# A change to a kernel

A Trainium2 kernel in Tile for eight cores. Each change is traced through the code before it is run; then its result is given, and at the end why.

## The inputs

From the reference program:

~~~python
kernel_name = 'mk_xattn_seq_d2_seqx_r8_ee323d'
~~~

The reference program's inputs, by name, type and shape, before any split over the cores:

~~~text
x: bfloat16 [16, 56, 128]
ctx_768: bfloat16 [16, 1500, 96]
L0_xattn_w_qkv: bfloat16 [128, 384]
L0_xattn_b_qkv: bfloat16 [384]
L0_xattn_w_so: bfloat16 [128, 128]
L0_xattn_b_so: bfloat16 [128]
L0_xattn_w_q: bfloat16 [128, 128]
L0_xattn_b_q: bfloat16 [128]
L0_xattn_w_k: bfloat16 [96, 128]
L0_xattn_b_k: bfloat16 [128]
L0_xattn_w_v: bfloat16 [96, 128]
L0_xattn_b_v: bfloat16 [128]
L0_xattn_w_co: bfloat16 [128, 128]
L0_xattn_b_co: bfloat16 [128]
L0_xattn_w1: bfloat16 [128, 512]
L0_xattn_b1: bfloat16 [512]
L0_xattn_w2: bfloat16 [512, 512]
L0_xattn_b2: bfloat16 [512]
L0_xattn_w3: bfloat16 [512, 128]
L0_xattn_b3: bfloat16 [128]
L0_xattn_ln_g: bfloat16 [128]
L0_xattn_ln_b: bfloat16 [128]
L1_xattn_Wq: bfloat16 [128, 1024]
L1_xattn_Wk: bfloat16 [96, 1024]
L1_xattn_Wv: bfloat16 [96, 1024]
L1_xattn_Wo: bfloat16 [1024, 128]
L1_xattn_bo: bfloat16 [128]
L1_xattn_gamma: bfloat16 [128]
L1_xattn_beta: bfloat16 [128]
~~~

## The kernel

This version passes the check below.

~~~python
import numpy as np
import concourse.bass as bass
import concourse.tile as tile
from concourse import mybir
from concourse.masks import make_identity
BF = mybir.dt.bfloat16
F32 = mybir.dt.float32
ALU = mybir.AluOpType
AX = mybir.AxisListType
ACT = mybir.ActivationFunctionType
ET = mybir.EngineType
NT, TK = 12, 125
NQ = 56
EPS = 1e-5
SUM_MIN, SUM_MAX = 1e-25, 1e34
SHIFT1 = 30.0
ALL = slice(0, 128)
def input_shard_spec():
    return {
        "x": (("core_a", "core_b", "hbm"), None, None),
        "ctx_768": (("core_a", "core_b", "hbm"), None, None),
    }
class K:
    pass
def load_all(tc, ins, pool, k):
    nc = tc.nc
    g = lambda n: ins["L0_xattn_" + n]
    h = lambda n: ins["L1_xattn_" + n]
    def t(name, shape, dt=BF):
        tt = pool.tile(shape, dt, name=name)
        setattr(k, name, tt)
        return tt
    def col(v):
        return v[:].rearrange("(p o) -> p o", o=1)
    def bc(v):
        return v[:].rearrange("(o n) -> o n", o=1).to_broadcast((128, 128))
    sp, ac, gp = nc.sync, nc.scalar, nc.gpsimd
    t("xt", [128, 128])
    nc.vector.memset(k.xt[:], 0.0)
    t("junk", [128, 256])
    nc.vector.memset(k.junk[:], 0.0)
    t("ident", [128, 128])
    make_identity(nc, k.ident[:])
    t("wqkv", [128, 384])
    ac.dma_start(out=k.wqkv[:], in_=g("w_qkv")[:])
    for b in range(2):
        sp.dma_start(out=k.xt[64 * b:64 * b + NQ, :], in_=ins["x"][b])
    m = np.zeros((128, 12), np.float32)
    for p in range(128):
        m[p, (p // 8) % 4] = 1.0 / np.sqrt(8.0)
        m[p, 4 + (p // 8) % 8] = 1.0 / np.sqrt(8.0)
    mtab = nc.inline_tensor(m, name="mask_tab")
    t("masks", [128, 12], F32)
    sp.dma_start(out=k.masks[:], in_=mtab[:])
    t("bqkv", [128, 3])
    sp.dma_start(out=k.bqkv[:], in_=g("b_qkv")[:].rearrange("(c p) -> p c", p=128))
    t("ctx", [TK, 2, NT, 97])
    nc.vector.memset(k.ctx[:, :, :, 96:97], 1.0)
    def ldctx(b, eng):
        eng.dma_start(out=k.ctx[:, b, :, 0:96], in_=ins["ctx_768"][b].rearrange("(p t) c -> p t c", t=NT))
    ldctx(0, sp)
    t("wk", [96, 128])
    sp.dma_start(out=k.wk[:], in_=g("w_k")[:])
    t("cols", [128, 7])
    cs = [g("ln_g"), g("ln_b"), g("b_q"), g("b_k"), g("b_v"), h("gamma"), h("beta")]
    order = [3, 0, 1, 2, 4, 5, 6]
    sp.dma_start(out=k.cols[:, 3:4], in_=col(cs[3]))
    t("wv", [96, 128])
    sp.dma_start(out=k.wv[:], in_=g("w_v")[:])
    t("wso", [128, 128])
    sp.dma_start(out=k.wso[:], in_=g("w_so")[:])
    for i in order[1:4]:
        sp.dma_start(out=k.cols[:, i:i + 1], in_=col(cs[i]))
    t("wq", [128, 128])
    sp.dma_start(out=k.wq[:], in_=g("w_q")[:])
    t("bso_bc", [128, 128])
    gp.dma_start(out=k.bso_bc[:], in_=bc(g("b_so")))
    for n, v in (("lng_bc", g("ln_g")), ("lnb_bc", g("ln_b")), ("bco_bc", g("b_co"))):
        t(n, [128, 128])
        gp.dma_start(out=getattr(k, n)[:], in_=bc(v))
    t("Wq", [128, 1024])
    sp.dma_start(out=k.Wq[:], in_=h("Wq")[:])
    t("Wk", [96, 1024])
    sp.dma_start(out=k.Wk[:], in_=h("Wk")[:])
    ldctx(1, sp)
    t("wco", [128, 128])
    sp.dma_start(out=k.wco[:], in_=g("w_co")[:])
    for i in order[4:]:
        sp.dma_start(out=k.cols[:, i:i + 1], in_=col(cs[i]))
    t("w1", [128, 512])
    sp.dma_start(out=k.w1[:], in_=g("w1")[:])
    t("b12", [128, 2, 4])
    sp.dma_start(out=k.b12[:, 0, :], in_=g("b1")[:].rearrange("(p c) -> p c", c=4))
    sp.dma_start(out=k.b12[:, 1, :], in_=g("b2")[:].rearrange("(p c) -> p c", c=4))
    t("w2", [128, 4, 512])
    sp.dma_start(out=k.w2[:], in_=g("w2")[:].rearrange("(p c) n -> p c n", c=4))
    t("w3", [128, 4, 128])
    sp.dma_start(out=k.w3[:], in_=g("w3")[:].rearrange("(p c) n -> p c n", c=4))
    t("Wv", [96, 1024])
    sp.dma_start(out=k.Wv[:], in_=h("Wv")[:])
    t("Wo", [64, 16, 128])
    sp.dma_start(out=k.Wo[:], in_=h("Wo")[:].rearrange("(h d) n -> d h n", d=64))
    for n, v in (("b3_bc", g("b3")), ("bo_bc", h("bo"))):
        t(n, [128, 128])
        sp.dma_start(out=getattr(k, n)[:], in_=bc(v))
def init(tc, pool, k):
    nc = tc.nc
    gp, dv = nc.gpsimd, nc.vector
    def z(eng, name, shape, dt=BF, val=0.0):
        tt = pool.tile(shape, dt, name=name)
        setattr(k, name, tt)
        eng.memset(tt[:], val)
        return tt
    z(dv, "va", [128, 16, 18])
    for b in range(2):
        dv.memset(k.va[64 * b:64 * b + NQ, :, 9 * b + 8:9 * b + 9], 1.0)
    z(dv, "saT", [128, 2, 64])
    z(dv, "half", [128, 1], F32, -0.5)
    z(dv, "one", [128, 1], F32, 1.0)
    for b in range(2):
        tt = pool.tile([97, 896], BF, name="qp%d" % b)
        setattr(k, "qp%d" % b, tt)
        gp.memset(tt[96:97, :], -SHIFT1)
    k.flag = pool.tile([1, 1], mybir.dt.int32, name="flag")
    z(dv, "recs", [128, 64], F32, 1.0)
    z(dv, "qb0", [128, 16, NQ])
    z(dv, "qb1", [128, 16, NQ])
    k.mine = pool.tile([128, 128], BF, name="mine")
    k.vx = pool.tile([TK, 2, NT, 8, 17], BF, name="vx")
    gp.memset(k.vx[:, 0, :, :, 16:17], 1.0)
    k.P0 = []
    for i in range(4):
        tt = pool.tile([128, 16, 64], BF, name="P0_%d" % i)
        gp.memset(tt[:, :, NQ:64], 1.0)
        k.P0.append(tt)
    k.P1 = [pool.tile([128, 896], BF, name="P1_%d" % i) for i in range(4)]
    gp.memset(k.vx[:, 1, :, :, 16:17], 1.0)
    for b in range(2):
        z(gp, "TT%d" % b, [128, 2, 128])
        z(gp, "n2_%d" % b, [128, 128])
        z(gp, "x2T%d" % b, [128, 128])
        z(gp, "n4_%d" % b, [128, 128])
        z(gp, "h2T%d" % b, [128, 4, 128])
def init_mask(tc, pool, k):
    k.mask56 = pool.tile([128, 8, NQ], BF, name="mask56")
    tc.nc.vector.tensor_copy(out=k.mask56[:], in_=k.masks[:, 4:12].unsqueeze(2).to_broadcast((128, 8, NQ)))
def init_late(tc, pool, k):
    nc = tc.nc
    gp, dv = nc.gpsimd, nc.vector
    k.par = pool.tile([128, 2], F32, name="par")
    mv = k.masks[:, 4:12].rearrange("p (c a) -> p a c", a=2)
    for i in range(2):
        dv.tensor_reduce(out=k.par[:, i:i + 1], in_=mv[:, i:i + 1, :], axis=AX.XY, op=ALU.add)
    dv.tensor_scalar(out=k.par[:], in0=k.par[:], scalar1=float(np.sqrt(8.0)), scalar2=None, op0=ALU.mult)
    k.wcop = pool.tile([128, 2, 128], BF, name="wcop")
    for par in range(2):
        gp.tensor_scalar(out=k.wcop[:, par, :], in0=k.wco[:], scalar1=k.par[:, par:par + 1], scalar2=None,
                         op0=ALU.mult)
    st = pool.tile([128, 6], F32, name="lnb_st")
    dv.bn_stats(out=st[:], in_=k.lnb_bc[:])
    k.lnb_mv = pool.tile([128, 2], F32, name="lnb_mv")
    dv.bn_aggr(out=k.lnb_mv[:], in_=st[:])
    k.lnb_c = pool.tile([128, 128], F32, name="lnb_c")
    gp.tensor_scalar(out=k.lnb_c[:], in0=k.lnb_bc[:], scalar1=k.lnb_mv[:, 0:1], scalar2=2.0 / 128,
                     op0=ALU.subtract, op1=ALU.mult)
    k.lnb_ve = pool.tile([128, 1], F32, name="lnb_ve")
    gp.tensor_scalar(out=k.lnb_ve[:], in0=k.lnb_mv[:, 1:2], scalar1=EPS, scalar2=None, op0=ALU.add)
    k.UT = pool.tile([96, 16, 2, 64], BF, name="UT")
    gp.memset(k.UT[:, :, :, NQ:64], 0.0)
    k.x3b = pool.tile([128, 128], F32, name="x3b")
    gp.memset(k.x3b[:], 0.0)
def moments(tc, P, src, sl, nm):
    nc = tc.nc
    st = P.w.tile([128, 6], F32, name="st" + nm)
    nc.vector.bn_stats(out=st[sl, :], in_=src)
    mv = P.w.tile([128, 2], F32, name="mv" + nm)
    nc.vector.bn_aggr(out=mv[sl, :], in_=st[sl, :])
    return mv
def stats(tc, P, k, src, sl, nm):
    nc = tc.nc
    mv = moments(tc, P, src, sl, nm)
    ve = P.w.tile([128, 1], F32, name="ve" + nm)
    nc.gpsimd.tensor_scalar(out=ve[sl, :], in0=mv[sl, 1:2], scalar1=EPS, scalar2=None, op0=ALU.add)
    rs = P.w.tile([128, 1], F32, name="rs" + nm)
    nc.gpsimd.tensor_tensor(out=rs[sl, :], in0=ve[sl, :], in1=k.half[sl, :], op=ALU.pow)
    return mv, rs
def normed(tc, dst, src, mv, rs, sl):
    tc.nc.vector.tensor_scalar(out=dst[sl, :], in0=src, scalar1=mv[sl, 0:1], scalar2=rs[sl, 0:1],
                               op0=ALU.subtract, op1=ALU.mult)
def evac(nc, act, out, in_):
    if act:
        nc.scalar.copy(out=out, in_=in_)
    else:
        nc.vector.tensor_copy(out=out, in_=in_)
def bank(P, where, dt=F32):
    n = 512 if dt == F32 else 1024
    if where == "s":
        t = P.sc.tile([128, 2, n], dt, name="scps")
        return t[:, 0, :]
    if where == "m":
        return P.m.tile([128, n], dt, name="mps")[:]
    return P.acc.tile([128, n], dt, name="accps" + where)[:]
def prep_ctxT(tc, P, k, b, where, act):
    nc = tc.nc
    for t0 in (0, 6):
        ps = bank(P, where[t0 // 6], BF)
        for i in range(6):
            nc.tensor.transpose(out=ps[0:97, i * 128:i * 128 + TK], in_=k.ctx[:, b, t0 + i, :],
                                identity=k.ident[0:TK, 0:TK])
        evac(nc, act, k.ctxT[:, b, t0:t0 + 6, :],
             ps[0:97, 0:768].rearrange("p (t x) -> p t x", x=128)[:, :, 0:TK])
        yield
def prep_k(tc, P, k, b, where, act):
    nc = tc.nc
    for i in range(3):
        ps = bank(P, where[i])
        nc.tensor.matmul(out=ps[:, 0:500], lhsT=k.wk[:],
                         rhs=k.ctxT[0:96, b, 4 * i:4 * i + 4, :].rearrange("p t n -> p (t n)"), start=True, stop=True)
        dst = k.kcT[:, b, 4 * i:4 * i + 4, :].rearrange("p t n -> p (t n)")
        if act:
            nc.scalar.activation(out=dst, in_=ps[:, 0:500], func=ACT.Identity, bias=k.cols32[:, 0:1])
        else:
            nc.vector.tensor_scalar(out=dst, in0=ps[:, 0:500], scalar1=k.cols[:, 3:4], scalar2=None, op0=ALU.add)
        yield
def prep_v(tc, P, k, b, where, act):
    nc = tc.nc
    for i in range(3):
        ps = bank(P, where[i])
        for j in range(4):
            nc.tensor.matmul(out=ps[0:TK, j * 128:(j + 1) * 128], lhsT=k.ctxT[0:96, b, 4 * i + j, :], rhs=k.wv[:],
                             start=(j == 0), stop=True, skip_group_check=True)
        evac(nc, act[i], k.vx[:, b, 4 * i:4 * i + 4, :, 0:16],
             ps[0:TK, :].rearrange("p (t c e) -> p t c e", t=4, c=8))
        yield
def prep_G1(tc, P, k, pool):
    nc = tc.nc
    WqT = pool.tile([128, 8, 128], BF, name="WqT")
    WkT = pool.tile([128, 8, 96], BF, name="WkT")
    ps = bank(P, "1", BF)
    for j in range(8):
        nc.tensor.transpose(out=ps[:, j * 128:(j + 1) * 128], in_=k.Wq[:, j * 128:(j + 1) * 128], identity=k.ident[:])
    nc.scalar.copy(out=WqT[:].rearrange("p j n -> p (j n)"), in_=ps[:])
    yield
    ps = bank(P, "1", BF)
    for j in range(8):
        nc.tensor.transpose(out=ps[:, j * 128:j * 128 + 96], in_=k.Wk[:, j * 128:(j + 1) * 128],
                            identity=k.ident[0:96, 0:96])
    nc.scalar.copy(out=WkT[:], in_=ps[:].rearrange("p (j n) -> p j n", n=128)[:, :, 0:96])
    yield
    k.G1 = pool.tile([128, 2, 8, 96], BF, name="G1")
    for half in range(2):
        pp = [bank(P, "m") for _ in range(2)]
        for jj in range(4):
            j = half * 4 + jj
            for par in range(2):
                nc.tensor.matmul(out=pp[par][:, jj * 96:(jj + 1) * 96], lhsT=WqT[64 * par:64 * par + 64, j, :],
                                 rhs=WkT[64 * par:64 * par + 64, j, :], start=(jj == 0), stop=True,
                                 skip_group_check=True)
        for par in range(2):
            nc.vector.tensor_copy(out=k.G1[:, par, half * 4:half * 4 + 4, :].rearrange("p j n -> p (j n)"),
                                  in_=pp[par][:, 0:384])
        yield
def warm(tc, P, k, n, where="m"):
    ps = bank(P, where)
    for _ in range(n):
        tc.nc.tensor.matmul(out=ps[:, 0:256], lhsT=k.junk[:, 0:128], rhs=k.junk[:], start=True, stop=True)
def prep_M1(tc, P, k, pool):
    nc = tc.nc
    WvT = pool.tile([64, 16, 96], BF, name="WvT")
    for half in range(2):
        ps = P.m.tile([128, 1024], BF, name="mps")
        for hh in range(8):
            h = half * 8 + hh
            nc.tensor.transpose(out=ps[0:64, hh * 128:hh * 128 + 96], in_=k.Wv[:, h * 64:(h + 1) * 64],
                                identity=k.ident[0:96, 0:96])
        nc.scalar.copy(out=WvT[:, half * 8:half * 8 + 8, :],
                       in_=ps[0:64, :].rearrange("p (j n) -> p j n", n=128)[:, :, 0:96])
        yield
    k.M1 = pool.tile([96, 16, 128], BF, name="M1")
    for q in range(4):
        ps = P.m.tile([128, 512], F32, name="mps")
        for hh in range(4):
            h = q * 4 + hh
            nc.tensor.matmul(out=ps[0:96, hh * 128:(hh + 1) * 128], lhsT=WvT[:, h, :], rhs=k.Wo[:, h, :],
                             start=(hh == 0), stop=True, skip_group_check=True)
        nc.scalar.mul(out=k.M1[:, q * 4:q * 4 + 4, :].rearrange("p j n -> p (j n)"), in_=ps[0:96, :], mul=0.125)
        yield
def self_attn(tc, P, k, truemax, bg, first):
    nc = tc.nc
    w, sc, mp = P.w, P.sc, P.m
    def step(site):
        for f in bg.get(site, ()):
            f()
    ps = mp.tile([128, 1024], BF, name="mps")
    nc.tensor.transpose(out=ps[:, 0:128], in_=k.xt[:], identity=k.ident[:])
    step("x")
    xT = w.tile([128, 128], BF, name="xT")
    nc.vector.tensor_copy(out=xT[:], in_=ps[:, 0:128])
    pq = mp.tile([128, 512], F32, name="mps")
    for i in range(2):
        nc.tensor.matmul(out=pq[:, i * 128:(i + 1) * 128], lhsT=k.wqkv[:, i * 128:(i + 1) * 128], rhs=xT[:],
                         start=(i == 0), stop=True, skip_group_check=True)
    pv = mp.tile([128, 512], F32, name="mps")
    nc.tensor.matmul(out=pv[:, 0:128], lhsT=xT[:], rhs=k.wqkv[:, 256:384], start=True, stop=True)
    step("qkv")
    kT = w.tile([128, 128], BF, name="kT")
    nc.vector.tensor_scalar(out=kT[:], in0=pq[:, 128:256], scalar1=k.bqkv[:, 1:2], scalar2=None, op0=ALU.add)
    qbd = w.tile([128, 2, 4, NQ], BF, name="qbd")
    for b in range(2):
        nc.vector.scalar_tensor_tensor(
            out=qbd[:, b], in0=pq[:, 64 * b:64 * b + NQ].unsqueeze(1).to_broadcast((128, 4, NQ)),
            scalar=k.bqkv[:, 0:1], in1=k.masks[:, 0:4].unsqueeze(2).to_broadcast((128, 4, NQ)), op0=ALU.add,
            op1=ALU.mult)
    if first:
        k.first_cols()
        init_mask(tc, k.pool, k)
    for b in range(2):
        rows = slice(64 * b, 64 * b + NQ)
        nc.vector.tensor_copy(out=k.va[rows, :, 9 * b:9 * b + 8],
                              in_=pv[rows, 0:128].rearrange("p (h d) -> p h d", d=8))
    Pe = w.tile([128, 4, 4, NQ], BF, name="Pe")
    if not truemax:
        for gp in range(2):
            s = sc.tile([128, 2, 512], F32, name="scps")
            for gi in range(2):
                g = gp * 2 + gi
                r = slice(32 * g, 32 * g + 32)
                for b in range(2):
                    nc.tensor.matmul(
                        out=s[64 * b:64 * b + 64, gi, 0:4 * NQ], lhsT=kT[r, 64 * b:64 * b + 64],
                        rhs=qbd[r, b].rearrange("p j q -> p (j q)"), start=True, stop=True)
            nc.scalar.activation(out=Pe[:, 2 * gp:2 * gp + 2, :, :].rearrange("p g j q -> p g (j q)"),
                                 in_=s[:, :, 0:4 * NQ], func=ACT.Exp)
    else:
        nc.vector.memset(Pe[:], 0.0)
        qz = w.tile([128, 2, 4, 64], BF, name="qz")
        nc.vector.memset(qz[:], 0.0)
        nc.vector.tensor_copy(out=qz[:, :, :, 0:NQ], in_=qbd[:])
        for gp in range(2):
            s = sc.tile([128, 2, 512], F32, name="scps")
            for gi in range(2):
                g = gp * 2 + gi
                r = slice(32 * g, 32 * g + 32)
                for b in range(2):
                    for j in range(4):
                        nc.tensor.matmul(out=s[64 * b:64 * b + 64, gi, j * NQ:(j + 1) * NQ],
                                         lhsT=qz[r, b, j, :], rhs=kT[r, 64 * b:64 * b + NQ],
                                         start=(j == 0), stop=True, skip_group_check=True)
            sv = s[:, :, 0:4 * NQ].rearrange("p g (j q) -> p g j q", j=4)
            mx = w.tile([128, 2, 4], F32, name="samx")
            nc.vector.tensor_reduce(out=mx[:], in_=sv, axis=AX.X, op=ALU.max)
            sd = w.tile([128, 2, 4, NQ], F32, name="sasd")
            nc.vector.tensor_tensor(out=sd[:], in0=sv, in1=mx[:].unsqueeze(3).to_broadcast((128, 2, 4, NQ)),
                                    op=ALU.subtract)
            pn = w.tile([128, 2, 4, NQ], BF, name="sapn")
            nc.scalar.activation(out=pn[:], in_=sd[:], func=ACT.Exp)
            pt = mp.tile([128, 1024], BF, name="mps")
            for gi in range(2):
                for j in range(4):
                    for b in range(2):
                        rows = slice(64 * b, 64 * b + NQ)
                        c0 = (gi * 4 + j) * 64
                        nc.tensor.transpose(out=pt[rows, c0:c0 + NQ], in_=pn[rows, gi, j, :],
                                            identity=k.ident[rows, 64 * b:64 * b + NQ])
            for b in range(2):
                rows = slice(64 * b, 64 * b + NQ)
                nc.vector.tensor_copy(out=Pe[rows, 2 * gp:2 * gp + 2, :, :],
                                      in_=pt[rows, 0:512].rearrange("p (g j q) -> p g j q", g=2, j=4)[:, :, :, 0:NQ])
    step("S")
    po = mp.tile([128, 512], F32, name="mps")
    for hh in range(16):
        nc.tensor.matmul(out=po[0:NQ, hh * 18:(hh + 1) * 18], lhsT=Pe[:, hh // 4, hh % 4, :], rhs=k.va[:, hh, :],
                         start=(hh == 0), stop=True, skip_group_check=True)
    pov = po[0:NQ, 0:288].rearrange("p (h b e) -> p h b e", b=2, e=9)
    rec = k.recs[0:NQ, 0:32].rearrange("p (h b) -> p h b", b=2)
    nc.vector.reciprocal(out=rec, in_=pov[:, :, :, 8])
    sa = w.tile([NQ, 2, 16, 8], BF, name="sa")
    nc.vector.tensor_tensor(
        out=sa[:], in0=pov[:, :, :, 0:8].rearrange("p h b d -> p b h d"),
        in1=rec.rearrange("p h b -> p b h").unsqueeze(3).to_broadcast((NQ, 2, 16, 8)), op=ALU.mult)
    step("AV")
    ps = mp.tile([128, 1024], BF, name="mps")
    for b in range(2):
        nc.tensor.transpose(out=ps[:, 64 * b:64 * b + NQ], in_=sa[:, b, :, :].rearrange("p h d -> p (h d)"),
                            identity=k.ident[0:NQ, 0:NQ])
    nc.vector.tensor_scalar(out=k.saT[:, :, 0:NQ], in0=ps[:, 0:128].rearrange("p (b q) -> p b q", b=2)[:, :, 0:NQ],
                            scalar1=k.bqkv[:, 2:3], scalar2=None, op0=ALU.add)
    step("sa")
    po = mp.tile([128, 512], F32, name="mps")
    nc.tensor.matmul(out=po[:, 0:128], lhsT=k.ident[:], rhs=k.xt[:], start=True, stop=False)
    nc.tensor.matmul(out=po[:, 0:128], lhsT=k.ident[:], rhs=k.bso_bc[:], start=False, stop=False)
    nc.tensor.matmul(out=po[:, 0:128], lhsT=k.saT[:].rearrange("p b q -> p (b q)"), rhs=k.wso[:], start=False, stop=True)
    mv, rs = stats(tc, P, k, po[:, 0:128], ALL, "1")
    n1 = w.tile([128, 128], BF, name="n1")
    normed(tc, n1, po[:, 0:128], mv, rs, ALL)
    step("ln")
    ps = mp.tile([128, 1024], BF, name="mps")
    nc.tensor.transpose(out=ps[:, 0:128], in_=n1[:], identity=k.ident[:])
    x1T = w.tile([128, 128], BF, name="x1T")
    nc.vector.tensor_scalar(out=x1T[:], in0=ps[:, 0:128], scalar1=k.cols[:, 0:1], scalar2=k.cols[:, 1:2],
                            op0=ALU.mult, op1=ALU.add)
    step("x1T")
    pq = mp.tile([128, 512], F32, name="mps")
    nc.tensor.matmul(out=pq[:, 0:128], lhsT=k.wq[:], rhs=x1T[:], start=True, stop=True)
    qbs = [k.qb0, k.qb1]
    q0 = w.tile([128, 128], BF, name="q0")
    nc.vector.tensor_scalar(out=q0[:], in0=pq[:, 0:128], scalar1=k.cols[:, 2:3], scalar2=None, op0=ALU.add)
    def qblock(b):
        for hf in range(2):
            r = slice(64 * hf, 64 * hf + 64)
            nc.vector.tensor_tensor(out=qbs[b][r, 8 * hf:8 * hf + 8, :],
                                    in0=q0[r, 64 * b:64 * b + NQ].unsqueeze(1).to_broadcast((64, 8, NQ)),
                                    in1=k.mask56[r], op=ALU.mult)
    qblock(0)
    step("pq")
    return x1T, qbs, qblock
class Attend0:
    layer = 0
    def __init__(self, tc, P, k, b, qb):
        self.__dict__.update(locals())
    def S(self, t):
        nc, k, b = self.tc.nc, self.k, self.b
        s = self.P.sc.tile([128, 2, 512], F32, name="scps")
        qf = self.qb[:].rearrange("p h q -> p (h q)")
        for hf in range(2):
            nc.tensor.matmul(out=s[0:TK, hf, 0:448], lhsT=k.kcT[:, b, t, :], rhs=qf[:, 448 * hf:448 * hf + 448],
                             start=True, stop=True)
        pt = k.P0[t % 4]
        nc.scalar.activation(out=pt[0:TK, :, 0:NQ].rearrange("p (f h) q -> p f h q", f=2),
                             in_=s[0:TK, :, 0:448].rearrange("p f (h q) -> p f h q", q=NQ), func=ACT.Exp)
    def acc_tiles(self):
        self.acc = [self.P.acc.tile([128, 512], F32, name="accps%d" % i)
                    for i in (range(2) if self.layer else (self.b,))]
    def AV(self, t):
        if t == 0:
            self.acc_tiles()
        for c in range(8):
            self.av(t, c, self.k.P0[t % 4][:, 2 * c:2 * c + 2, :].rearrange("p h q -> p (h q)"))
    def av(self, t, c, lhsT):
        nc, k = self.tc.nc, self.k
        nc.tensor.matmul(out=self.acc[0][:, c * 17:(c + 1) * 17], lhsT=lhsT[0:TK, :], rhs=k.vx[:, self.b, t, c, :],
                         start=(t == 0 and c == 0), stop=(t == NT - 1), skip_group_check=True)
    def slow(self):
        nc, k, w, P, b = self.tc.nc, self.k, self.P.w, self.P, self.b
        qsh = w.tile([128, 16, 64], BF, name="qsh")
        nc.vector.memset(qsh[:], 0.0)
        nc.vector.tensor_copy(out=qsh[:, :, 0:NQ], in_=self.qb[:])
        self.acc_tiles()
        for c in range(8):
            slow_chunk(self, c, lambda c: qsh[:, 2 * c:2 * c + 2, :].rearrange("p h q -> p (h q)"), k.kcT, 128)
    def post(self):
        tc, P, k, b = self.tc, self.P, self.k, self.b
        nc = tc.nc
        w, mp = P.w, P.m
        sl = slice(64 * b, 64 * b + NQ)
        c0 = self.acc[0][:, 0:136].rearrange("p (c e) -> p c e", e=17)
        rec = k.recs[:, 32 + 8 * b:40 + 8 * b]
        nc.vector.reciprocal(out=rec, in_=c0[:, :, 16])
        U = w.tile([128, 8, 16], BF, name="U0")
        nc.vector.tensor_tensor(out=U[:], in0=c0[:, :, 0:16], in1=rec.unsqueeze(2).to_broadcast((128, 8, 16)),
                                op=ALU.mult)
        yield
        yield
        ps = mp.tile([128, 1024], BF, name="mps")
        nc.tensor.transpose(out=ps[:, 0:128], in_=U[:].rearrange("p c e -> p (c e)"), identity=k.ident[:])
        TT = getattr(k, "TT%d" % b)
        nc.vector.tensor_scalar(out=TT[:, :, 64 * b:64 * b + NQ],
                                in0=ps[:, 0:128].rearrange("p (a q) -> p a q", a=2)[:, :, 0:NQ],
                                scalar1=k.cols[:, 4:5], scalar2=None, op0=ALU.add)
        yield
        po = mp.tile([128, 512], F32, name="mps")
        nc.tensor.matmul(out=po[:, 0:128], lhsT=self.x1T[:], rhs=k.ident[:], start=True, stop=False)
        nc.tensor.matmul(out=po[:, 0:128], lhsT=k.ident[:], rhs=k.bco_bc[:], start=False, stop=False)
        for par in range(2):
            nc.tensor.matmul(out=po[:, 0:128], lhsT=TT[:, par, :], rhs=k.wcop[:, par, :], start=False,
                             stop=(par == 1))
        mv, rs = stats(tc, P, k, po[sl, 0:128], sl, "2")
        n2 = getattr(k, "n2_%d" % b)
        normed(tc, n2, po[sl, 0:128], mv, rs, sl)
        for _ in range(5):
            yield
        def tr(n, g, bb, dst):
            ps = mp.tile([128, 1024], BF, name="mps")
            nc.tensor.transpose(out=ps[:, 0:128], in_=n[:], identity=k.ident[:])
            nc.vector.tensor_scalar(out=dst, in0=ps[:, 64 * b:64 * b + NQ], scalar1=k.cols[:, g:g + 1],
                                    scalar2=k.cols[:, bb:bb + 1], op0=ALU.mult, op1=ALU.add)
        x2T = getattr(k, "x2T%d" % b)
        tr(n2, 0, 1, x2T[:, sl])
        yield
        w1v = k.w1[:].rearrange("p (n c) -> p c n", c=4)
        w2v = k.w2[:].rearrange("p a (n c) -> p a c n", c=4)
        def ff(li, mms):
            ph = mp.tile([128, 512], F32, name="mps")
            nc.tensor.matmul(out=ph[:, 0:4 * NQ].rearrange("p (c q) -> p c q", c=4), lhsT=k.ident[:],
                             rhs=k.b12[:, li, :].unsqueeze(2).to_broadcast((128, 4, NQ)), start=True, stop=False,
                             skip_group_check=True)
            for c in range(4):
                mms(ph[:, c * NQ:(c + 1) * NQ], c)
            return ph
        def m1(o, c):
            nc.tensor.matmul(out=o, lhsT=w1v[:, c, :], rhs=x2T[:, sl], start=False, stop=True, skip_group_check=True)
        ph = ff(0, m1)
        h1T = w.tile([128, 4, NQ], BF, name="h1T")
        nc.vector.tensor_scalar(out=h1T[:].rearrange("p c q -> p (c q)"), in0=ph[:, 0:4 * NQ], scalar1=0.0,
                                scalar2=None, op0=ALU.max)
        yield
        def m2(o, c):
            for kc in range(4):
                nc.tensor.matmul(out=o, lhsT=w2v[:, kc, c, :], rhs=h1T[:, kc, :], start=False, stop=(kc == 3),
                                 skip_group_check=True)
        ph = ff(1, m2)
        h2T = getattr(k, "h2T%d" % b)
        nc.vector.tensor_scalar(out=h2T[:, :, 64 * b:64 * b + NQ],
                                in0=ph[:, 0:4 * NQ].rearrange("p (c q) -> p c q", c=4), scalar1=0.0, scalar2=None,
                                op0=ALU.max)
        yield
        po = mp.tile([128, 512], F32, name="mps")
        nc.tensor.matmul(out=po[:, 0:128], lhsT=x2T[:], rhs=k.ident[:], start=True, stop=False)
        nc.tensor.matmul(out=po[:, 0:128], lhsT=k.ident[:], rhs=k.b3_bc[:], start=False, stop=False)
        for kc in range(4):
            nc.tensor.matmul(out=po[:, 0:128], lhsT=h2T[:, kc, :], rhs=k.w3[:, kc, :], start=False, stop=(kc == 3))
        mv, rs = stats(tc, P, k, po[sl, 0:128], sl, "3")
        def f(name, n=1):
            return w.tile([128, n], F32, name=name)
        a, junk, x3 = f("ga", 128), f("gj", 128), f("x3", 128)
        cov, vq, m4, v4, rs4 = f("cov"), f("vq"), f("m4"), f("v4"), f("rs4")
        nc.vector.scalar_tensor_tensor(out=a[sl, :], in0=po[sl, 0:128], scalar=mv[sl, 0:1], in1=k.lng_bc[sl, :],
                                       op0=ALU.subtract, op1=ALU.mult)
        ma = moments(tc, P, a[sl, :], sl, "4")
        nc.vector.scalar_tensor_tensor(out=junk[sl, :], in0=a[sl, :], scalar=1.0, in1=k.lnb_c[sl, :], op0=ALU.mult,
                                       op1=ALU.mult, accum_out=cov[sl, :])
        nc.vector.tensor_scalar(out=vq[sl, :], in0=ma[sl, 1:2], scalar1=rs[sl, :], scalar2=cov[sl, :], op0=ALU.mult,
                                op1=ALU.add)
        nc.vector.tensor_scalar(out=v4[sl, :], in0=vq[sl, :], scalar1=rs[sl, :], scalar2=k.lnb_ve[sl, :],
                                op0=ALU.mult, op1=ALU.add)
        nc.gpsimd.tensor_tensor(out=rs4[sl, :], in0=v4[sl, :], in1=k.half[sl, :], op=ALU.pow)
        nc.vector.scalar_tensor_tensor(out=x3[sl, :], in0=a[sl, :], scalar=rs[sl, 0:1], in1=k.lnb_bc[sl, :],
                                       op0=ALU.mult, op1=ALU.add)
        nc.vector.tensor_scalar(out=m4[sl, :], in0=ma[sl, 0:1], scalar1=rs[sl, :], scalar2=k.lnb_mv[sl, 0:1],
                                op0=ALU.mult, op1=ALU.add)
        n4 = getattr(k, "n4_%d" % b)
        nc.vector.tensor_scalar(out=n4[sl, :], in0=x3[sl, :], scalar1=m4[sl, :], scalar2=rs4[sl, :],
                                op0=ALU.subtract, op1=ALU.mult)
        nc.gpsimd.tensor_tensor(out=k.x3b[sl, :], in0=x3[sl, :], in1=k.bo_bc[sl, :], op=ALU.add)
        for _ in range(8):
            yield
        hT = w.tile([128, NQ], BF, name="hT")
        tr(n4, 5, 6, hT[:])
        yield
        self.qp = getattr(k, "qp%d" % b)
        for hf in range(2):
            ps = mp.tile([128, 512], F32, name="mps")
            for hh in range(8):
                h = hf * 8 + hh
                nc.tensor.matmul(out=ps[0:96, hh * NQ:(hh + 1) * NQ], lhsT=k.G1[:, h % 2, h // 2, :], rhs=hT[:],
                                 start=(hh == 0), stop=True, skip_group_check=True)
            evac(nc, hf, self.qp[0:96, hf * 448:(hf + 1) * 448], ps[0:96, 0:448])
            yield
def slow_chunk(at, c, lhs, kT, kd):
    nc, k, w, P, b = at.tc.nc, at.k, at.P.w, at.P, at.b
    ss = []
    mx = w.tile([128, 3], F32, name="mx")
    for i, nk in enumerate((2, 1)):
        s = P.sc.tile([128, 2, 512], F32, name="scps")
        for u in range(nk):
            t0 = (2 * i + u) * 4
            nc.tensor.matmul(out=s[:, u, 0:500], lhsT=lhs(c), rhs=kT[0:kd, b, t0:t0 + 4, :].rearrange("p t n -> p (t n)"),
                             start=True, stop=True)
        nc.vector.tensor_reduce(out=mx[:, i:i + 1], in_=s[:, 0:nk, 0:500], axis=AX.XY, op=ALU.max)
        ss.append(s)
    nc.vector.tensor_reduce(out=mx[:, 2:3], in_=mx[:, 0:2], axis=AX.X, op=ALU.max, negate=True)
    pn = w.tile([128, 3, 500], BF, name="pn")
    nc.scalar.activation(out=pn[:, 0:2, :], in_=ss[0][:, :, 0:500], func=ACT.Exp, bias=mx[:, 2:3])
    nc.scalar.activation(out=pn[:, 2, :], in_=ss[1][:, 0, 0:500], func=ACT.Exp, bias=mx[:, 2:3])
    pnf = pn[:].rearrange("p a n -> p (a n)")
    for t0 in (0, 6):
        tp = P.m.tile([128, 1024], BF, name="mps")
        for i in range(6):
            t = t0 + i
            nc.tensor.transpose(out=tp[0:TK, i * 128:(i + 1) * 128], in_=pnf[:, t * TK:(t + 1) * TK], identity=k.ident[:])
        pt = w.tile([128, 768], BF, name="pslow")
        nc.vector.tensor_copy(out=pt[0:TK, :], in_=tp[0:TK, 0:768])
        for i in range(6):
            at.av(t0 + i, c, pt[:, i * 128:(i + 1) * 128])
def range_check(tc, P, k):
    nc = tc.nc
    c = P.w.tile([128, 64], F32, name="rc_c")
    bad = P.w.tile([128, 64], F32, name="rc_b")
    cnt = P.w.tile([128, 1], F32, name="rc_n")
    nc.vector.tensor_scalar(out=c[:], in0=k.recs[:], scalar1=1.0 / SUM_MAX, scalar2=1.0 / SUM_MIN, op0=ALU.max,
                            op1=ALU.min)
    nc.vector.scalar_tensor_tensor(out=bad[:], in0=c[:], scalar=1.0, in1=k.recs[:], op0=ALU.mult,
                                   op1=ALU.not_equal, accum_out=cnt[:])
    pf = P.m.tile([128, 512], F32, name="mps")
    nc.tensor.matmul(out=pf[0:1, 0:1], lhsT=cnt[:], rhs=k.one[:], start=True, stop=True)
    nc.scalar.copy(out=k.flag[:], in_=pf[0:1, 0:1])
class Attend1(Attend0):
    layer = 1
    def S(self, t):
        nc, k, b = self.tc.nc, self.k, self.b
        s = self.P.sc.tile([128, 2, 512], F32, name="scps")
        for hf in range(2):
            nc.tensor.matmul(out=s[0:TK, hf, 0:448], lhsT=k.ctxT[:, b, t, :],
                             rhs=self.qp[:, hf * 448:(hf + 1) * 448], start=True, stop=True)
        nc.scalar.activation(out=k.P1[t % 4][0:TK, :].rearrange("p (f n) -> p f n", f=2), in_=s[0:TK, :, 0:448],
                             func=ACT.Exp)
    def AV(self, t):
        if t == 0:
            self.acc_tiles()
        for c in range(7):
            self.av(t, c, self.k.P1[t % 4][:, c * 128:(c + 1) * 128])
    def av(self, t, c, lhsT):
        col = (c % 4) * 97
        self.tc.nc.tensor.matmul(out=self.acc[c // 4][:, col:col + 97], lhsT=lhsT[0:TK, :],
                                 rhs=self.k.ctx[:, self.b, t, :],
                                 start=(t == 0 and c % 4 == 0), stop=(t == NT - 1), skip_group_check=True)
    def slow(self):
        self.acc_tiles()
        for c in range(7):
            slow_chunk(self, c, lambda c: self.qp[0:96, c * 128:(c + 1) * 128], self.k.ctxT, 96)
    def post(self, check=True):
        tc, P, k, b = self.tc, self.P, self.k, self.b
        nc = tc.nc
        w, mp = P.w, P.m
        sl = slice(64 * b, 64 * b + NQ)
        U = w.tile([128, 7, 96], BF, name="U1")
        pts = []
        for bk, n in ((0, 4), (1, 3)):
            a = self.acc[bk][:, 0:97 * n].rearrange("p (c e) -> p c e", e=97)
            c0 = 4 * bk
            rec = k.recs[:, 48 + 7 * b + c0:48 + 7 * b + c0 + n]
            nc.vector.reciprocal(out=rec, in_=a[:, :, 96])
        for bk, n in ((0, 4), (1, 3)):
            a = self.acc[bk][:, 0:97 * n].rearrange("p (c e) -> p c e", e=97)
            c0 = 4 * bk
            rec = k.recs[:, 48 + 7 * b + c0:48 + 7 * b + c0 + n]
            if bk and b:
                for c in range(n):
                    nc.scalar.activation(out=U[:, c0 + c, :], in_=a[:, c, 0:96], func=ACT.Copy, scale=rec[:, c:c + 1])
            else:
                nc.vector.tensor_tensor(out=U[:, c0:c0 + n, :], in0=a[:, :, 0:96],
                                        in1=rec.unsqueeze(2).to_broadcast((128, n, 96)), op=ALU.mult)
        yield
        yield
        UT = k.UT[:, :, b, :]
        ps = mp.tile([128, 1024], BF, name="mps")
        ps2 = mp.tile([128, 1024], BF, name="mps")
        for c in range(7):
            o = ps[0:96, c * 128:(c + 1) * 128] if c < 4 else ps2[0:96, (c - 4) * 128:(c - 3) * 128]
            nc.tensor.transpose(out=o, in_=U[:, c, :], identity=k.ident[:])
        nc.vector.tensor_copy(out=UT[:, 0:9, 0:NQ], in_=ps[0:96, 0:504].rearrange("p (h q) -> p h q", q=NQ))
        nc.vector.tensor_copy(out=UT[:, 9, 0:8], in_=ps[0:96, 504:512])
        evac(nc, b, UT[:, 9, 8:NQ], ps2[0:96, 0:48])
        evac(nc, b, UT[:, 10:16, 0:NQ], ps2[0:96, 48:384].rearrange("p (h q) -> p h q", q=NQ))
        yield
        if not b:
            return
        po = mp.tile([128, 512], F32, name="mps")
        for h in range(16):
            nc.tensor.matmul(out=po[:, 0:128], lhsT=k.UT[:, h].rearrange("p b q -> p (b q)"), rhs=k.M1[:, h, :],
                             start=(h == 0), stop=(h == 15))
        if check:
            range_check(tc, P, k)
        nc.vector.tensor_tensor(out=k.mine[:], in0=po[:, 0:128], in1=k.x3b[:], op=ALU.add)
        yield
def chain(*gens):
    for g in gens:
        for _ in g:
            yield
def drain(g):
    for _ in g:
        pass
def pipeline(tc, P, k, pool, truemax, first=True):
    nc = tc.nc
    if first:
        k.pool = pool
        k.ctxT = pool.tile([97, 2, NT, TK], BF, name="ctxT")
        k.kcT = pool.tile([128, 2, NT, TK], BF, name="kcT")
        k.cols32 = pool.tile([128, 1], F32, name="cols32")
        k.first_cols = lambda: nc.vector.tensor_copy(out=k.cols32[:], in_=k.cols[:, 3:4])
        g1 = prep_G1(tc, P, k, pool)
        ct = prep_ctxT(tc, P, k, 0, "01", True)
        kk = prep_k(tc, P, k, 0, "sss", True)
        v = prep_v(tc, P, k, 0, "00m", (True, True, False))
        def nx(g, n=1):
            return [lambda: next(g, None)] * n
        def wm(n, where="m"):
            return [lambda: warm(tc, P, k, n, where)]
        warm(tc, P, k, 10, "s")
        bg = {"x": wm(2, "s"), "qkv": wm(4, "s"), "S": nx(ct) + wm(3, "1"), "AV": nx(ct) + wm(3),
              "ln": nx(kk, 2) + nx(v) + nx(g1), "x1T": nx(kk), "pq": nx(g1) + nx(v)}
        late = {3: nx(v), 1: nx(g1), 2: nx(g1), 11: [lambda: qblock(1)]}
    else:
        bg = {}
    x1T, qbs, qblock = self_attn(tc, P, k, truemax, bg, first)
    a0 = [Attend0(tc, P, k, b, qbs[b]) for b in range(2)]
    a1 = [Attend1(tc, P, k, b, None) for b in range(2)]
    for a in a0:
        a.x1T = x1T
    def link(b):
        a1[b].qp = a0[b].qp
    if truemax:
        qblock(1)
        for b in range(2):
            a0[b].slow()
            drain(a0[b].post())
            link(b)
            a1[b].slow()
            drain(a1[b].post(False))
        return
    init_late(tc, pool, k)
    prep_b = chain(prep_ctxT(tc, P, k, 1, "mm", False), prep_k(tc, P, k, 1, "mmm", False),
                   prep_v(tc, P, k, 1, "mmm", (False,) * 3))
    bgs = [prep_b]
    posts = []
    def advance(gens):
        while gens:
            try:
                next(gens[0])
                return True
            except StopIteration:
                gens.pop(0)
        return False
    tiles = [(a, t) for a in (a0[0], a0[1], a1[0], a1[1]) for t in range(NT)]
    n = len(tiles)
    for i in range(n + 2):
        if i < n:
            a, t = tiles[i]
            if a.layer == 1 and t == 0:
                while advance(posts):
                    advance(bgs)
                link(a.b)
            if a is a0[1] and t == 0:
                drain(prep_b)
            a.S(t)
            for f in late.get(i, ()):
                f()
            advance(posts)
        if i >= 2:
            a, t = tiles[i - 2]
            a.AV(t)
            if t == NT - 1:
                if a.layer == 1:
                    while advance(bgs):
                        pass
                posts.append(a.post())
                if a is a0[0]:
                    bgs.append(prep_M1(tc, P, k, pool))
            advance(posts)
        if i > 1 and (i < NT or i >= NT + 4):
            advance(bgs)
    while advance(posts):
        pass
def kernel(tc, ins, outs):
    nc = tc.nc
    k, P = K(), K()
    with tc.sbuf_pool(name="const", bufs=1) as cp, tc.sbuf_pool(name="work", bufs=2) as wp, \
            tc.psum_pool(name="sc", bufs=2) as scp, tc.psum_pool(name="acc", bufs=1) as accp, \
            tc.psum_pool(name="mp", bufs=2) as mpp:
        P.w, P.sc, P.acc, P.m = wp, scp, accp, mpp
        every = cp.tile([128, 8, 128], BF, name="every")
        with tc.manual_schedule(engines={ET.PE, ET.Activation, ET.DVE, ET.Pool, ET.SP}):
            load_all(tc, ins, cp, k)
            init(tc, cp, k)
            pipeline(tc, P, k, cp, False)
        bad = nc.values_load(k.flag[0:1, 0:1], min_val=0, max_val=128 * 64)
        with tc.If(bad > 0, preferred_fallthrough_block=False):
            pipeline(tc, P, k, cp, True, first=False)
        with tc.collective(replica_groups=[list(range(8))], shared_outs=[every[:]], sems=1) as cc:
            (recv,) = cc.sems
            cc.remote_dma_broadcast_einops(every[:], k.mine[:], remote_sem=recv, repeat="R p f -> S p R f")
            cc.wait_inc(recv, 16, acquire=[every[:]])
        for b in range(2):
            nc.sync.dma_start(out=outs[0][:].rearrange("(r b) q d -> b q r d", b=2)[b],
                              in_=every[64 * b:64 * b + NQ, :, :])
~~~

## The check

Each version is built for the chip and then run in the instruction-level simulator with its race detector on. The run must end, and the outputs must be finite and agree with the reference within bounds. A version can fail by a data race, a semaphore race, a deadlock, NaN or inf, wrong values, a read of memory that it has not written, or a refusal by the build. The simulator fills memory that was never written with NaN and refuses most reads of bytes that still belong to an earlier tile. Tile gives a tile its slot at its first write; tiles of one tag take their slots in the order in which the code first writes them, while other ready work may be reordered; a deadlock over slots is found when the kernel is built. The race detector takes semaphore waits and drains, with what follows from them, as order. Queue order serves between TensorE's matmuls and transposes, except in the row-tile case below; on another engine it does not order a compute instruction's write after an earlier compute instruction's read, whatever the distance. It also counts as data races, when nothing orders them, two engines on one PSUM bank and 32-partition quadrant, reads included; two matmuls from different row tiles of one tiling mode into one bank and quadrant; and two Pool instructions in which different Q7 cores both read or both write the same 16 partitions, the cores being counted from each operand's start partition. A wait on an engine's compute instruction covers its earlier compute instructions. Most reads of SBUF or PSUM bytes last written under another tensor's name are refused, padding included.

## Change 1, to the kernel above

~~~diff
--- before.py
+++ after.py
@@ -67,8 +67,12 @@
     sp.dma_start(out=k.cols[:, 3:4], in_=col(cs[3]))
     t("wv", [96, 128])
     sp.dma_start(out=k.wv[:], in_=g("w_v")[:])
+    t("Wq", [128, 1024])
+    sp.dma_start(out=k.Wq[:], in_=h("Wq")[:])
     t("wso", [128, 128])
     sp.dma_start(out=k.wso[:], in_=g("w_so")[:])
+    t("Wk", [96, 1024])
+    sp.dma_start(out=k.Wk[:], in_=h("Wk")[:])
     for i in order[1:4]:
         sp.dma_start(out=k.cols[:, i:i + 1], in_=col(cs[i]))
     t("wq", [128, 128])
@@ -78,10 +82,6 @@
     for n, v in (("lng_bc", g("ln_g")), ("lnb_bc", g("ln_b")), ("bco_bc", g("b_co"))):
         t(n, [128, 128])
         gp.dma_start(out=getattr(k, n)[:], in_=bc(v))
-    t("Wq", [128, 1024])
-    sp.dma_start(out=k.Wq[:], in_=h("Wq")[:])
-    t("Wk", [96, 1024])
-    sp.dma_start(out=k.Wk[:], in_=h("Wk")[:])
     ldctx(1, sp)
     t("wco", [128, 128])
     sp.dma_start(out=k.wco[:], in_=g("w_co")[:])
@@ -116,7 +116,7 @@
         dv.memset(k.va[64 * b:64 * b + NQ, :, 9 * b + 8:9 * b + 9], 1.0)
     z(dv, "saT", [128, 2, 64])
     z(dv, "half", [128, 1], F32, -0.5)
-    z(dv, "one", [128, 1], F32, 1.0)
+    z(dv, "ones", [128, 128], BF, 1.0)
     for b in range(2):
         tt = pool.tile([97, 896], BF, name="qp%d" % b)
         setattr(k, "qp%d" % b, tt)
@@ -236,7 +236,7 @@
     nc = tc.nc
     WqT = pool.tile([128, 8, 128], BF, name="WqT")
     WkT = pool.tile([128, 8, 96], BF, name="WkT")
-    ps = bank(P, "1", BF)
+    ps = bank(P, "0", BF)
     for j in range(8):
         nc.tensor.transpose(out=ps[:, j * 128:(j + 1) * 128], in_=k.Wq[:, j * 128:(j + 1) * 128], identity=k.ident[:])
     nc.scalar.copy(out=WqT[:].rearrange("p j n -> p (j n)"), in_=ps[:])
@@ -554,7 +554,8 @@
                 h = hf * 8 + hh
                 nc.tensor.matmul(out=ps[0:96, hh * NQ:(hh + 1) * NQ], lhsT=k.G1[:, h % 2, h // 2, :], rhs=hT[:],
                                  start=(hh == 0), stop=True, skip_group_check=True)
-            evac(nc, hf, self.qp[0:96, hf * 448:(hf + 1) * 448], ps[0:96, 0:448])
+            for e in range(2):
+                evac(nc, e, self.qp[0:96, hf * 448 + e * 224:hf * 448 + (e + 1) * 224], ps[0:96, e * 224:(e + 1) * 224])
             yield
 def slow_chunk(at, c, lhs, kT, kd):
     nc, k, w, P, b = at.tc.nc, at.k, at.P.w, at.P, at.b
@@ -585,15 +586,16 @@
 def range_check(tc, P, k):
     nc = tc.nc
     c = P.w.tile([128, 64], F32, name="rc_c")
-    bad = P.w.tile([128, 64], F32, name="rc_b")
-    cnt = P.w.tile([128, 1], F32, name="rc_n")
-    nc.vector.tensor_scalar(out=c[:], in0=k.recs[:], scalar1=1.0 / SUM_MAX, scalar2=1.0 / SUM_MIN, op0=ALU.max,
+    bad = P.w.tile([128, 64], BF, name="rc_b")
+    nc.gpsimd.tensor_scalar(out=c[:], in0=k.recs[:], scalar1=1.0 / SUM_MAX, scalar2=1.0 / SUM_MIN, op0=ALU.max,
                             op1=ALU.min)
-    nc.vector.scalar_tensor_tensor(out=bad[:], in0=c[:], scalar=1.0, in1=k.recs[:], op0=ALU.mult,
-                                   op1=ALU.not_equal, accum_out=cnt[:])
-    pf = P.m.tile([128, 512], F32, name="mps")
-    nc.tensor.matmul(out=pf[0:1, 0:1], lhsT=cnt[:], rhs=k.one[:], start=True, stop=True)
-    nc.scalar.copy(out=k.flag[:], in_=pf[0:1, 0:1])
+    nc.gpsimd.tensor_tensor(out=bad[:], in0=c[:], in1=k.recs[:], op=ALU.not_equal)
+    return bad
+def range_flag(tc, P, k, bad):
+    nc = tc.nc
+    pf = bank(P, "0")
+    nc.tensor.matmul(out=pf[:, 0:64], lhsT=k.ones[:], rhs=bad[:], start=True, stop=True)
+    nc.vector.tensor_reduce(out=k.flag[:], in_=pf[0:1, 0:64], axis=AX.X, op=ALU.add)
 class Attend1(Attend0):
     layer = 1
     def S(self, t):
@@ -635,6 +637,8 @@
             c0 = 4 * bk
             rec = k.recs[:, 48 + 7 * b + c0:48 + 7 * b + c0 + n]
             if bk and b:
+                if check:
+                    bad = range_check(tc, P, k)
                 for c in range(n):
                     nc.scalar.activation(out=U[:, c0 + c, :], in_=a[:, c, 0:96], func=ACT.Copy, scale=rec[:, c:c + 1])
             else:
@@ -655,12 +659,12 @@
         yield
         if not b:
             return
+        if check:
+            range_flag(tc, P, k, bad)
         po = mp.tile([128, 512], F32, name="mps")
         for h in range(16):
             nc.tensor.matmul(out=po[:, 0:128], lhsT=k.UT[:, h].rearrange("p b q -> p (b q)"), rhs=k.M1[:, h, :],
                              start=(h == 0), stop=(h == 15))
-        if check:
-            range_check(tc, P, k)
         nc.vector.tensor_tensor(out=k.mine[:], in0=po[:, 0:128], in1=k.x3b[:], op=ALU.add)
         yield
 def chain(*gens):
@@ -681,15 +685,15 @@
         g1 = prep_G1(tc, P, k, pool)
         ct = prep_ctxT(tc, P, k, 0, "01", True)
         kk = prep_k(tc, P, k, 0, "sss", True)
-        v = prep_v(tc, P, k, 0, "00m", (True, True, False))
+        v = prep_v(tc, P, k, 0, "10m", (True, False, False))
         def nx(g, n=1):
             return [lambda: next(g, None)] * n
         def wm(n, where="m"):
             return [lambda: warm(tc, P, k, n, where)]
         warm(tc, P, k, 10, "s")
-        bg = {"x": wm(2, "s"), "qkv": wm(4, "s"), "S": nx(ct) + wm(3, "1"), "AV": nx(ct) + wm(3),
-              "ln": nx(kk, 2) + nx(v) + nx(g1), "x1T": nx(kk), "pq": nx(g1) + nx(v)}
-        late = {3: nx(v), 1: nx(g1), 2: nx(g1), 11: [lambda: qblock(1)]}
+        bg = {"x": wm(2, "s"), "qkv": wm(4, "s"), "S": nx(ct) + wm(3, "1"), "AV": nx(ct) + nx(g1),
+              "ln": nx(kk, 2) + nx(v) + nx(g1), "x1T": nx(kk), "pq": nx(v)}
+        late = {3: nx(v), 1: nx(g1), 2: nx(g1), 10: [lambda: qblock(1)]}
     else:
         bg = {}
     x1T, qbs, qblock = self_attn(tc, P, k, truemax, bg, first)
~~~

### Trace

**Step 1. The hunks, in order.**
- `load_all`: the `Wq` and `Wk` loads move earlier on the SP queue, around `wso`.
- `init`: `one` [128,1] F32 becomes `ones` [128,128] BF, set by a DVE memset.
- `prep_G1`: the first bank goes from `"1"` to `"0"` (tags `accps0`/`accps1`).
- `Attend0.post`: each `qp` half is evacuated in two parts of 224 columns, DVE then ACT.
- `range_check`: both operations run on Pool, `bad` is BF, and `cnt` is gone. The new `range_flag` uses `accps0`, a matmul with `ones` and a DVE reduce into the int32 `flag`.
- `Attend1.post`: `range_check` moves in front of the ACT scaling, and `range_flag` in front of `po`.
- `pipeline`: `prep_v` takes banks `"10m"` with engines (ACT, DVE, DVE). A `g1` step replaces a warm-up at `AV` and leaves `pq`. `qblock(1)` moves from 11 to 10.

**Step 2. Loads.** `t("Wq", [128, 1024])` and `t("Wk", [96, 1024])` keep their names and shapes, and each is created once in a bufs=1 pool. The first readers are the transposes of `prep_G1`, traced long after `load_all`. The dependency is on the tile, so queue position changes only arrival time. Nothing is read unwritten.

**Step 3. The removed name.** Does anything still use `k.one`? The only printed reader was the old matmul in `range_check`, which is gone. `k.ones` is fully written by `z(dv, "ones", [128, 128], BF, 1.0)`. SBUF growth is about 250 bytes per partition, partly offset by the narrower `bad` and the missing `cnt`.

**Step 4. The two accumulator tags, by hand.** The pool has bufs=1, so each tag is one slot. In traced order:
- `S`: `ct` trip 0 uses accps0 with an ACT evacuation, then the warm-up writes accps1.
- `AV`: `ct` trip 1 uses accps1 (ACT), then `g1` part 1 uses accps0 (ACT copy to `WqT`).
- `ln`: `kk` twice in `sc`, `v` trip 0 in accps1 (ACT), `g1` part 2 in accps1 (ACT copy to `WkT`).
- `x1T`: the third `kk`.
- `pq`: `v` trip 1 in accps0 (DVE).
- i=2: `AV(0)` of `a0[0]` takes accps0.
- i=14: `a0[1]` takes accps1.

Can PE wait on something queued behind itself? Each new owner waits for the evacuation of the previous one, or, after the warm-up, which no one reads, for its matmuls alone. That evacuation is already earlier on ACT or DVE, and needs only earlier PE work. For example, `v` trip 1 waits for the `WqT` copy, which waits for the transposes at `AV`. Every edge points backward, so there is no cycle.

**Step 5. Counts and operands of those generators.** `g1` has four yields: `AV`, `ln`, i=1 and i=2 make four calls. `G1` is complete before `a0[0].post` starts at i=13. `v` is stepped at `ln`, `pq` and i=3, covering t 0–3, 4–7 and 8–11. `AV(0)` is traced at i=2 and `AV(8)` at i=10, so each `vx` slice precedes its reader. `v` trip 0 needs `ctxT` t 0–3, written at `S`.

At `AV`, the removed `wm(3)` wrote an `mps` tile that no one read. Its absence removes one slot rotation and no wait that another access needs.

The Wk transposes write 96 of each 128 columns, and the copy takes `[:, :, 0:96]`. The Wq tile is 1024 BF, exactly one 2 KiB bank.

**Step 6. `qblock(1)` at i=10.** It reads `q0` and `mask56`, both written in `self_attn`, and writes `qb1`. The first reader is `a0[1].S(0)` at i=12. The margin is two trips.

**Step 7. Split `qp` evacuation.** For hf=0 the destinations are 0:224 and 224:448; for hf=1 they are 448:672 and 672:896. The sources are 0:224 and 224:448 of `ps`, so all 896 columns are covered.

DVE and ACT now read one PSUM bank on the same quadrants, in different columns. Is that a bank conflict? The Trainium skill's PSUM page counts reads against reads, even in disjoint columns, as a collision. Here both reads are of the single tile `ps`, and Tile orders any two engines on the same bank of one tensor. The second evacuation therefore waits for the first. The `mps` slot is released only after both, and `a1[b].S` depends on both writers of `qp`.

**Step 8. `range_check` on Pool.** All operands (`recs`, `c`, `bad`) lie in SBUF, so Pool may touch them. The order inside `post` for b=1 is: both reciprocals, then the bk=0 product, then at bk=1 the check. Writers of `recs` are columns 0:32 (self-attention, rows 0:56), 32:48 (`a0`), 48:55 and 55:62 (`a1`). The remainder holds 1.0 from the memset. All are traced before the Pool read, across engines, so Tile places a wait.

The second Pool operation reads `c` from the first. Both start at partition 0, so each core reads its own 16 partitions, and no other Pool instruction reads `recs`.

Values: a normal reciprocal lies in [1e-34, 1e25], so the clamp returns it unchanged and `not_equal` gives 0. A hit gives 1.0, exact in BF.

**Step 9. Is `bad` always bound?** It is assigned only under `bk and b` with `check`. It is used after `if not b: return`, under `check`. With b=1 and bk=1 the branch is always entered. The slow path passes `post(False)` and uses neither.

**Step 10. `range_flag`.** `pf = bank(P, "0")` takes accps0 from `a1[1].acc[0]`. Its last readers are the reciprocal and the bk=0 product on DVE, both before the transposes; nothing reads `acc[0]` later. PE waits for them, with no dependence on this matmul.

The matmul has K=128, M=128, N=64 with both operands BF, and `start=True` in its own bank. Row 0 holds the column counts, and the reduce sums 64 of them, at most 8192, exact in fp32.

The output is `k.flag`, int32 [1,1] in SBUF, from a one-partition PSUM source, which is legal for DVE. Could the builder object to an add reduction into int32? The code writes a 4-byte output, not a 16-bit one; the printed lines do not show the rule, and the Trainium skill does not say. This stays an open risk.

`values_load` then reads `flag` after its one writer. The conditional path's accps0 use follows the reduce.

**Step 11. Weighing.** No conflict, cycle or unwritten read was found. The riskiest new access is the DVE and ACT pair on one `ps` bank, closed by `for e in range(2)` evacuating the same tile `ps`, which Tile serializes. The remaining doubt is the integer output of `tensor_reduce(out=k.flag[:], ... op=ALU.add)`, which could bring a build refusal. The forecast is a pass.

Verdict before the run: it passes the check (chance of passing: 69 in 100).

### Result

The version was refused by the build.

~~~text
AssertionError: tensor_tensor on nc.gpsimd: not_equal with in0 dt.float32, in1 dt.float32 and out dt.bfloat16 has no Pool-engine datapath: with a floating-point out the Pool engine runs only pow, or add, subtract and mult on floating-point inputs (neuron-cc: NCC_IBIR766 "the Pool engine only supports pow/add/subtract/mult for float TensorTensor", or NCC_IXCG966 / NCC_IXCG083 when in0 is a 32- or 64-bit integer); use nc.vector.tensor_tensor
~~~

## Trying a fix

The build refuses `nc.gpsimd.tensor_tensor` with `not_equal`: `in0` and `in1` are float32, `out` is bfloat16, and with a floating-point output Pool runs only pow, add, subtract and mult. These are `c`, `k.recs` and `bad` in `range_check`. The line that sets it off is the change's `nc.gpsimd.tensor_tensor(out=bad[:], in0=c[:], in1=k.recs[:], op=ALU.not_equal)`; the comparison ran on `nc.vector` before. Step 8 checked memory, cores and values, but not the operation. A repair that keeps this `tensor_tensor` comparison needs an engine that has it and an output of nonnegative ones and zeros, since signed differences could cancel in the sum. DVE supplies both, as the message advises. The `max`/`min` clamp was accepted just before and stays on Pool. The other Pool `tensor_tensor` calls use only `pow` or `add`.

~~~diff
--- before.py
+++ after.py
@@ -590,5 +590,5 @@
     nc.gpsimd.tensor_scalar(out=c[:], in0=k.recs[:], scalar1=1.0 / SUM_MAX, scalar2=1.0 / SUM_MIN, op0=ALU.max,
                             op1=ALU.min)
-    nc.gpsimd.tensor_tensor(out=bad[:], in0=c[:], in1=k.recs[:], op=ALU.not_equal)
+    nc.vector.tensor_tensor(out=bad[:], in0=c[:], in1=k.recs[:], op=ALU.not_equal)
     return bad
 def range_flag(tc, P, k, bad):
~~~

DVE has the comparison, and both inputs start at partition 0. Tile makes DVE wait for Pool's `c`; the Pool clamp waits only for earlier DVE writes of `recs`, so no cycle arises. The matmul then waits for `bad`. `ones` adds 256 bytes per partition, while `one`, `cnt` and the narrower two-slot `bad` free more. The hidden risk is the later `tensor_reduce` into int32 `k.flag`, which the build had not reached. It looks legal, so a pass is more likely. Chance of passing: 80 in 100.

The patched version was refused by the build.

~~~text
ValueError: Not accumulating in float32! This might be a precision bug. Fix or silence `with nc.allow_low_precision(reason=...):`
~~~

### A second try, on top of the first

The run shows that the first fault is gone and that another one, which it hid, now stops the build. The message names no instruction; it refuses an accumulation whose result is not float32. In the change, `range_flag` ends with `nc.vector.tensor_reduce(out=k.flag[:], in_=pf[0:1, 0:64], axis=AX.X, op=ALU.add)`, and `k.flag` is int32. The other add reduction, into `k.par`, has an F32 output and belongs to the passing kernel, so this line is the likely source; step 10 left its int32 output open. The old code summed through `cnt` in F32 and converted with a plain copy. A repair can sum the 64 column counts into an F32 tile and convert afterwards, since `values_load` reads an integer. Silencing the message would only step round the check.

~~~diff
--- before.py
+++ after.py
@@ -596,5 +596,7 @@
     pf = bank(P, "0")
     nc.tensor.matmul(out=pf[:, 0:64], lhsT=k.ones[:], rhs=bad[:], start=True, stop=True)
-    nc.vector.tensor_reduce(out=k.flag[:], in_=pf[0:1, 0:64], axis=AX.X, op=ALU.add)
+    tot = P.w.tile([1, 1], F32, name="rc_n")
+    nc.vector.tensor_reduce(out=tot[:], in_=pf[0:1, 0:64], axis=AX.X, op=ALU.add)
+    nc.vector.tensor_copy(out=k.flag[:], in_=tot[:])
 class Attend1(Attend0):
     layer = 1
~~~

The sum now lands in float32, and only a copy changes the type, as the passing kernel did on ACT. The count is at most 8192 and stays exact. Tile orders the copy after the reduce, and `values_load` after the copy. The new tile reuses the freed tag `rc_n`, so it needs no more space than before the change. What remains is that the schedule, the slots and the race detector have not yet judged the rest of the change. Chance of passing: 85 in 100.

The patched version passed the check.

The run confirms that the patched version builds and passes the whole check; it was not run on a chip. It also bears out the reading of the second message. The patch cures both faults and silences nothing. It gives up the comparison on Pool: DVE has it back, waits there for Pool's clamp, and gains one small copy into `k.flag`. No other printed place needs the same mending. No run tested any other hunk alone.

## Why change 1 failed

The first refusal rests on a rule that its message prints: a Pool `tensor_tensor` with a floating-point output has a short list of operations, and the comparison is not on it. Before the change the comparison was a `scalar_tensor_tensor` on `nc.vector`, which protected it. The limit does not extend to max and min in a Pool `tensor_scalar`, since the clamp stayed on Pool and passed.

The second rule concerns the dtype in which a sum is written: unless `allow_low_precision` silences it, the build refuses an add reduction whose output is not float32, even where the output is four bytes wide and the counts are small integers. Before the change `accum_out=cnt[:]` was an F32 tile, and only the ACT copy made the value an integer.

On a chip. The build refuses this version, so no program exists and nothing reaches a chip.

The trace in hindsight. Step 8 went wrong. It visited the line and closed it on the operands lying in SBUF, "so Pool may touch them", then went on to core slices and clamp values. It never tested `op=ALU.not_equal` with a `BF` output as an operation for that engine. The printed code gave a cue: the comparison had stood on `nc.vector`, and every `nc.gpsimd.tensor_tensor` of the passing kernel used pow or add.

Step 10 raised the right doubt about the add reduction into int32, and step 11 kept it as a possible refusal by the build. Its comfort that the output has 4 bytes did not hold. The passing kernel's reductions and `accum_out` tiles are all F32, which should have given that doubt more weight than the DVE and ACT pair on one `ps` bank, where step 7's account of the order holds.

Step 3's "partly offset" is also wrong, though it has no part in either refusal. `ones` adds 252 bytes per partition over `one`, but the work pool has `bufs=2`, so before padding the narrower `bad` frees 2 × 128 bytes and the missing `cnt` 2 × 4, which is more than the growth.

To carry over. When an elementwise operation moves from `nc.vector` to `nc.gpsimd` as a `tensor_tensor`, check the operation together with its input and output dtypes against what Pool's `tensor_tensor` can run, not only the memory of its operands. When a sum moves to a new instruction, let it write float32, and convert to an integer with a separate copy.
